# A change to a kernel

A Trainium2 kernel in raw Bass. Each change is traced through the code before it is run; then its result is given, and at the end why.

## The inputs

From the reference program:

~~~python
kernel_name = 'mk_decoder_preln_d2_seqx_r8_9673e3'
~~~

The reference program's inputs, by name, type and shape:

~~~text
x: float32 [32, 64, 256]
ctx_512: float32 [32, 64, 64]
L0_attn_Wq: float32 [256, 256]
L0_attn_Wk: float32 [256, 256]
L0_attn_Wv: float32 [256, 256]
L0_attn_Wp: float32 [256, 256]
L0_ffn_gate_w: float32 [64, 256]
L0_ffn_gu_w: float32 [64, 128, 256]
L0_ffn_dp_w: float32 [64, 256, 64]
L0_ffn_sh_gate_w: float32 [64, 256]
L0_ffn_sh_up_w: float32 [64, 256]
L0_ffn_sh_down_w: float32 [256, 64]
L0_ffn_sh_gate1_w: float32 [1, 256]
L1_attn_w_project: float32 [768, 256]
L1_attn_w_out: float32 [256, 256]
L1_xattn_Wq: float32 [2048, 256]
L1_xattn_w_kc_q: float32 [16, 128, 192]
L1_xattn_w_kc_kv: float32 [16, 128, 64]
L1_xattn_W_qr: float32 [16, 192, 64]
L1_xattn_W_kr: float32 [16, 64, 64]
L1_xattn_Wo: float32 [256, 2048]
L1_ffn_gate_w: float32 [256, 768]
L1_ffn_up_w: float32 [256, 768]
L1_ffn_down_w: float32 [768, 256]
L1_ffn_gate_scale: float32 [768]
L1_ffn_up_scale: float32 [768]
L1_ffn_down_scale: float32 [256]
~~~

## The kernel

This version passes the check below. Parts that the changes do not touch are left out, as marked.

~~~python
from collections import namedtuple
from contextlib import ExitStack
import concourse.bass as bass
from concourse import mybir
F32 = mybir.dt.float32
BF16 = mybir.dt.bfloat16
F16 = mybir.dt.float16
I32 = mybir.dt.int32
ALU = mybir.AluOpType
ACT = mybir.ActivationFunctionType
AX = mybir.AxisListType
P = 128
SEQ = 64
# ... lines 14 to 20 stand in the diff
KV = 8
CTX = 64
EXPERTS = 64
NE = EXPERTS + 2
PAIRS = NE // 2
WCOLS = 2 * DC * P + D
# ... lines 27 to 33 stand in the diff
DCQ = 192
EPS = 1e-5
ROUND = 1.5 * 2.0 ** 23
F8STEP = 1.5 * 2.0 ** 20
F8MIN = 2.0 ** -6
# ... lines 39 to 50 stand in the diff
l_q_ps l_q l_rope l_s_ps l_sub l_exp l_p l_pt_ps l_pt l_cT_ps l_cT l_o_ps
y_done out_stored
""".split()
Signals = namedtuple("Signals", SIGNALS)
STATS = (("bn", 6), ("mv", 2), ("ve", 1), ("rstd", 1), ("am", 1), ("sc", 1), ("dq", 1), ("c3", 3), ("mx", 48), ("mr", 48),
         ("rr", 48), ("rmax", 16), ("l", 32), ("rl", 32), ("m8", 8), ("nm", 1), ("sg", 1), ("a", 16), ("b", 16), ("c", 16))
Stats = namedtuple("Stats", [name for name, _ in STATS])
class Place:
    sem = last = i = None
    steps = done = u = 0
def build(nc, x_in, ctx_in, consts, maskb, l0w, router, experts, wproj, wout, wqrT, wkrT, wkcqT, wq,
          wkckv, woT, ffn_w, ffn_scale, down_scale, out):
    with ExitStack() as ctx:
# ... lines 64 to 83 stand in the diff
        cst = sb("cst", [P, C_END])
# ... lines 85 to 97 left out
        wsum = sb("wsum", [P, 16])
        wabs = wsum[:, 0:4]
# ... lines 100 to 129 stand in the diff
            at[0] += n
            return r
# ... lines 132 to 134 left out
        wout_s = region(P, DC * D).rearrange("p (c n) -> p c n", c=DC)
        fcols = 2 * DC * FFN + FC * D
# ... lines 137 to 153 stand in the diff
        wkckv_s = xT_hi[:, 0, :].bitcast(F32).rearrange("p (h n) -> p h n", h=HEADS)
# ... lines 155 to 157 left out
        def b3(ap, n):
            return ap.unsqueeze(2).broadcast_to([ap.shape[0], ap.shape[1], n])
        def rep(ap, n):
            return ap.unsqueeze(1).broadcast_to([ap.shape[0], n, ap.shape[1]])
        def g16(ap, n):
            return ap.rearrange("p (h d) -> p h d", d=n)
        @block.sync
        def _(sp):
            for free in (S.h32, S.h_lo, S.s2_done):
                sp.sem_inc(free, 2)
            sp.sem_inc(S.acc_read, 1)
            sp.dma_start(cst[:], consts).then_inc(S.const_loaded, 16)
            sp.dma_start(mraw[:], maskb).then_inc(S.const_loaded, 16)
            sp.dma_start(l0raw, l0w).then_inc(S.l0_loaded, 16)
# ... lines 172 to 181 stand in the diff
            for dst, src in ((wproj_s, wproj), (wout_s, wout), (fsc, ffn_scale), (dsc, down_scale)):
                sp.dma_start(dst, src).then_inc(S.w1_loaded, 16)
            sp.dma_start(woT_s[:, 0], woT[:, 0]).then_inc(S.woT_even, 16)
            sp.dma_start(woT_s[:, 1], woT[:, 1]).then_inc(S.woT_odd, 16)
            for m in range(2, 8):
                sp.wait_ge(S.p_an_ps, m - 1)
                sp.dma_start(woT_s[:, m % 2], woT[:, m]).then_inc((S.woT_even, S.woT_odd)[m % 2], 16)
            sp.wait_ge(S.p_an_ps, 8)
            sp.dma_start(fraw, ffn_w).then_inc(S.f_loaded, 16)
            with sp.Fori(0, BLOCKS) as nb:
                sp.wait_ge(S.y_done, nb + 1)
                sp.dma_start(out[:, bass.ds(nb * TPB, TPB), :], x[:, bass.ds(nb * TPB, TPB), :]).then_inc(S.out_stored, 16)
            sp.wait_ge(S.out_stored, 16 * BLOCKS)
        @block.tensor
        def _(pe):
# ... lines 197 to 202 left out
            pe.wait_ge(S.consts_ready, 1)
            pe.wait_ge(S.prep, 1)
            pe.matmul(psW[0][:, 0:4], ones[:], wsum[:, 0:4], start=True, stop=True).then_inc(S.sums_ps, 1)
            pe.wait_ge(S.tern_ready, 1)
            def probs_T(u, exp_done, n, out_signal):
                pe.wait_ge(exp_done, n)
                transposes(psS[u], chunks(E[u], 8)).then_inc(out_signal, 1)
            with pe.Fori(0, TILES // SLOTS) as i:
                t = [SLOTS * i + u for u in slot]
                n = [SLOTS * i + (u + 1) for u in slot]
                for u in slot:
                    pe.wait_ge(S.a_xn, n[u])
# ... lines 215 to 246 left out
                for u in slot:
                    pe.wait_ge(S.a_yn, n[u])
                    transposes(psW[u], chunks(qkv[u], 2)).then_inc(S.a_yT_ps, 1)
# ... lines 250 to 254 left out
                for u in slot:
                    pe.wait_ge(S.x_xn, n[u])
                    pe.wait_ge(S.x_kv, n[u])
                    transposes(psW[u], chunks(xn[u], 2) + chunks(E[u], 2)).then_inc(S.x_opT_ps, 1)
# ... lines 259 to 264 stand in the diff
                                last = pe.matmul(psS[u][64 * b:64 * b + 64, 512 * r:512 * r + 512],
# ... lines 266 to 268 left out
                        last.then_inc((S.x_s_ps0, S.x_s_ps1)[c], 1)
                    for u in slot:
                        probs_T(u, (S.x_exp0, S.x_exp1)[c], n[u], (S.x_pt_ps0, S.x_pt_ps1)[c])
                    for u in slot:
                        pe.wait_ge((S.x_pt0, S.x_pt1)[c], n[u])
# ... lines 274 to 280 stand in the diff
                        last.then_inc((S.x_y_ps0, S.x_y_ps1)[c], 1)
                for u in slot:
                    pe.wait_ge(S.m_xn, n[u])
                    transposes(psW[u], chunks(xn[u], 2)).then_inc(S.m_xT_ps, 1)
                for u in slot:
                    pe.wait_ge(S.m_xT, n[u])
                    for c in range(DC):
# ... lines 288 to 305 stand in the diff
                pe.wait_ge(S.rwx_ready, g + 1)
# ... lines 307 to 310 left out
                last.then_inc(S.gu_ps, 1)
# ... lines 312 to 324 stand in the diff
                expert_in(nb, 0, 0)
# ... lines 326 to 330 left out
                expert_in(nb, PAIRS - 1, 0)
# ... lines 332 to 337 stand in the diff
                if m:
# ... lines 339 to 470 left out
        def _(act):
            def copy(o, i, **kw):
                return act.activation(o, i, ACT.Copy, **kw)
            act.wait_ge(S.const_loaded, 32)
            def pt_copy(u, ps_done, n, out_signal):
                act.wait_ge(ps_done, n)
                copy(PT[u].rearrange("p m q -> p (m q)"), psS[u]).then_inc(out_signal, 1)
            def values_bd(u, src, dst):
                for b in range(2):
                    for j in range(2):
                        last = copy(dst[64 * j:64 * j + 64, b, :, j, :], src[64 * b:64 * b + 64, :, j, :])
                return last
            act.wait_ge(S.pool_init, 1)
# ... lines 484 to 505 stand in the diff
                    act.wait_ge(S.a_yT_ps, n[u])
                    copy(opT[u][:, 0:2].rearrange("p c q -> p (c q)"), psW[u][:, 0:256]).then_inc(S.a_yT, 1)
                for u in slot:
# ... lines 509 to 513 left out
                    for b in range(2):
                        for j in range(2):
                            last = copy(vbx[u][64 * j:64 * j + 64, b, :, j, :], c3[64 * b:64 * b + 64])
# ... lines 517 to 527 stand in the diff
                    act.wait_ge(S.m_xT_ps, n[u])
                    copy(opT[u][:, 0:2].rearrange("p c q -> p (c q)"), psW[u][:, 0:256]).then_inc(S.m_xT, 1)
# ... lines 530 to 534 left out
                for u in slot:
# ... lines 536 to 542 stand in the diff
                act.activation(b_sg[s], PS[:, 3 * s, :], ACT.Silu, scale=1.0 / WSCALE).then_inc(S.sg, 1)
# ... lines 544 to 550 stand in the diff
                expert_unit(nb, PAIRS - 1, 0)
            for m in range(8):
                act.wait_ge(S.p_g_ps, m + 1)
                copy(E[0][0:96, 0:256], PS[0:96, 0, 0:256]).then_inc(S.p_g, 1)
                act.wait_ge(S.p_t_ps, m + 1)
                copy(E[0][:, 256:384], PS[:, 1, 0:128]).then_inc(S.p_t, 1)
# ... lines 557 to 562 stand in the diff
                nl = [SLOTS * i + (u + 1) for u in slot]
                for u in slot:
                    act.wait_ge(S.a_xT_ps, n[u])
                    copy(opT[u][:, 0:2].rearrange("p c q -> p (c q)"), psW[u][:, 0:256]).then_inc(S.a_xT, 1)
                for u in slot:
                    act.wait_ge(S.a_qkv_ps, n[u])
                    copy(qkv[u][:, 0:D], psW[u][:, 0:D], scale=HD ** -0.5)
                    copy(qkv[u][:, D:3 * D], psW[u][:, D:3 * D]).then_inc(S.a_qkv, 1)
                for u in slot:
                    act.wait_ge(S.a_qkv, n[u])
# ... lines 573 to 582 stand in the diff
                    act.wait_ge(S.a_yT_ps, n[u])
                    copy(opT[u][:, 0:2].rearrange("p c q -> p (c q)"), psW[u][:, 0:256]).then_inc(S.a_yT, 1)
                for u in slot:
# ... lines 586 to 592 stand in the diff
                    last.then_inc(S.x_vbd, 1)
                    act.wait_ge(S.x_opT, n[u])
# ... lines 595 to 598 left out
                    act.wait_ge(S.l_q_ps, nl[u])
# ... lines 600 to 606 stand in the diff
                    act.wait_ge(S.l_cT_ps, nl[u])
                    copy(kq[u], psS[u]).then_inc(S.l_cT, 1)
                for u in slot:
                    act.wait_ge(S.m_xT_ps, n[u])
                    copy(opT[u][:, 0:2].rearrange("p c q -> p (c q)"), psW[u][:, 0:256]).then_inc(S.m_xT, 1)
# ... lines 612 to 616 left out
            with act.Fori(0, BLOCKS) as nb:
                for m in range(FC):
                    s = m % 2
                    act.wait_ge(S.gu_ps, nb * FC + (DONE_B + m + 1))
                    act.activation(b_sg[s], PS[:, 3 * s, :], ACT.Silu, scale=fsc[:, m:m + 1]).then_inc(S.sg, 1)
                    act.wait_ge(S.h32, nb * FC + (DONE_B + m + 3))
                    act.wait_ge(S.s2_done, nb * FC + (DONE_B + m + 1))
                    copy(b_hi[s], b_h[s]).then_inc(S.h_hi, 1)
        @block.gpsimd
        def _(pool):
            pool.memset(nhalf[:], -0.5)
# ... lines 628 to 638 stand in the diff
            pool.tensor_copy(mbias[:], mraw[:])
            pool.tensor_copy(ident_h[:], ident).then_inc(S.consts_ready, 1)
            pool.wait_ge(S.consts_ready, 1)
            def rsqrt(u, var, n, rstd):
                pool.wait_ge(var, n)
                pool.tensor_tensor(T[u].rstd, T[u].ve, nhalf[:], ALU.pow).then_inc(rstd, 1)
# ... lines 645 to 675 left out
            with pool.Fori(0, BLOCKS) as nb:
# ... lines 677 to 679 left out
                with pool.Fori(0, (PAIRS - 3) // 2) as j:
                    for s in range(2):
                        pool.wait_ge(S.gu_ps, nb * PAIRS + 2 * j + (s + 1))
                        spread_routing(nb, 2 * j + (s + 2), s)
                        expert_lo(nb, 2 * j + s, s)
                pool.wait_ge(S.gu_ps, nb * PAIRS + (PAIRS - 2))
                spread_routing(nb, PAIRS - 1, 0)
                expert_lo(nb, PAIRS - 3, 0)
                expert_lo(nb, PAIRS - 2, 1)
# ... lines 689 to 696 stand in the diff
                nl = [SLOTS * i + (u + 1) for u in slot]
                for u in slot:
                    rsqrt(u, S.a_var, n[u], S.a_rstd)
                for u in slot:
                    pool.wait_ge(S.a_qkT, n[u])
# ... lines 702 to 721 left out
        def _(dve):
            at = Place()
            def step(ins):
                ins.then_inc(at.sem, 1)
                at.done += 1
            def mine():
                if at.done:
                    dve.wait_ge(at.sem, (SLOTS * at.steps) * at.i + (at.steps * at.u + at.done))
                else:
                    dve.wait_ge(at.last[0], (SLOTS * at.last[1]) * at.i + at.last[1] * (at.u + 1))
# ... lines 732 to 763 left out
            def xt(t):
                return x[:, bass.ds(t, 1), :].rearrange("p a d -> p (a d)")
            def norm(t, var, rstd, xn_done=None, after=None):
                def moments(u, n, mine):
                    if after is not None:
                        dve.wait_ge(after, n)
                        dve.sem_inc(S.dve_passed, 1)
                    step(dve.bn_stats(T[u].bn, xt(t[u])))
                    mine()
                    dve.sem_inc(S.dve_passed, 1)
                    step(dve.bn_aggr(T[u].mv, T[u].bn))
                    mine()
# ... lines 776 to 782 stand in the diff
                        ins.then_inc(xn_done, 1)
                return (moments, 2), (apply, 1 if xn_done is None else 0)
            def less_max(scores, sub_done):
                def stage(u, n, mine):
# ... lines 787 to 793 stand in the diff
                    dve.wait_ge(S.m_hi, n)
                    for c in range(DC):
                        last = dve.tensor_tensor(xT_lo[:, c, bass.ds(t[u] * P, P)], opT[u][:, c], xT_hi[:, c, bass.ds(t[u] * P, P)], ALU.subtract)
                    if done is None:
                        step(last)
                    else:
                        last.then_inc(done, 1)
                return stage, 0 if done else 1
            with dve.Fori(0, TILES // SLOTS) as i:
                t = [SLOTS * i + u for u in slot]
# ... lines 804 to 810 stand in the diff
                    step(dve.reciprocal(T[u].sc, T[u].am))
# ... lines 812 to 820 stand in the diff
                    ps = g16(psW[u][:, 0:3 * D], HD)
                    Eq = E[u][:, 0:3 * D]
# ... lines 823 to 835 left out
                    step(dve.tensor_tensor(g16(Eq, HD), ps, b3(T[u].rr, HD), ALU.mult))
# ... lines 837 to 860 stand in the diff
                    mine()
# ... lines 862 to 878 left out
                def quantize_o(u, n, mine):
# ... lines 880 to 895 left out
                    dve.tensor_tensor(xt(t[u]), xt(t[u]), E[u][:, 0:D], ALU.add).then_inc(S.a_done, 1)
# ... lines 897 to 912 stand in the diff
                    dve.wait_ge(S.m_lg_ps, n)
# ... lines 914 to 923 left out
                def weigh(u, n, mine):
# ... lines 925 to 939 left out
                    mine()
# ... lines 941 to 953 stand in the diff
                dve.scalar_tensor_tensor(b_a[s], PS[:, 3 * s + 1, :], 1.0 / WSCALE, b_sg[s], ALU.mult, ALU.mult).then_inc(S.prod, 1)
# ... lines 955 to 967 stand in the diff
            dve.tensor_scalar(fexp, fexp, F8MIN, F8STEP, ALU.max, ALU.mult).then_inc(S.prep, 1)
            dve.wait_ge(S.prep, 14)
            dve.tensor_tensor(fraw, fraw, fexp, ALU.add).then_inc(S.prep, 1)
            dve.wait_ge(S.prep, 15)
            dve.tensor_tensor(fraw, fraw, fexp, ALU.subtract).then_inc(S.prep, 1)
# ... lines 973 to 975 left out
            dve.tensor_tensor(fw16, fraw, fexp, ALU.add).then_inc(S.f_ready, 1)
            with dve.Fori(0, TILES // SLOTS) as i:
                t = [SLOTS * i + u for u in slot]
                n = [SLOTS * i + (u + 1 + TILES) for u in slot]
# ... lines 980 to 986 stand in the diff
                    mine()
                    dve.wait_ge(S.a_y_ps, n)
                    dve.tensor_tensor(g16(qkv[u][:, 0:D], HD), g16(psW[u][:, 0:D], HD), b3(T[u].rl[:, 0:16], HD), ALU.mult).then_inc(S.a_yn, 1)
                def attn_o(u, n, mine):
                    dve.wait_ge(S.a_o_ps, n)
# ... lines 992 to 1002 stand in the diff
                stages(stage_steps["c"], i, n,
# ... lines 1004 to 1006 left out
            with dve.Fori(0, BLOCKS) as nb:
                for m in range(FC):
                    s = m % 2
                    dve.wait_ge(S.sg, nb * FC + (DONE_B + m + 1))
# ... lines 1011 to 1019 stand in the diff
        return np.ascontiguousarray(w.reshape(-1, 128, w.shape[1]).transpose(1, 0, 2))
# ... lines 1021 to 1037 left out
    maskb[:, SEQ:] = np.tile(np.eye(SEQ), (1, 2))
# ... lines 1039 to 1044 left out
    ew = np.zeros((P, PAIRS, WCOLS), f)
    ew[:, :, :2 * D] = gu.reshape(PAIRS, 2, 2, 64, DC, P).transpose(5, 0, 2, 4, 1, 3).reshape(P, PAIRS, 2 * D)
    ew[:, :, 2 * D:] = dp.reshape(PAIRS, 2, D, 64).transpose(1, 3, 0, 2).reshape(P, PAIRS, D)
    return dict(
        x_in=np.ascontiguousarray(a["x"].reshape(TILES, P, D).transpose(1, 0, 2)),
        ctx_in=np.ascontiguousarray(a["ctx_512"].reshape(TILES, P, CTX).transpose(1, 0, 2)),
# ... lines 1051 to 1057 stand in the diff
        wkcqT=np.ascontiguousarray(a["L1_xattn_w_kc_q"].reshape(HEADS, P, 2, 96).transpose(3, 0, 2, 1)),
# ... lines 1059 to 1078 left out
~~~

## The check

Each version is built for the chip and then run in the instruction-level simulator with its race detector on. The run must end, and the outputs must be finite and agree with the reference within bounds. A version can fail by a data race, a semaphore race, a deadlock, NaN or inf, wrong values, a read of memory that it has not written, or a refusal by the build. The simulator fills memory that was never written with NaN and refuses most reads of bytes that still belong to an earlier tile.

## Change 1, to the kernel above

~~~diff
--- before.py
+++ after.py
@@ -14,7 +14,7 @@
 D = 256
 DC = D // P
 TILES = 16
-SLOTS = 2
+SLOTS = 4
 HEADS = 16
 HD = D // HEADS
 XHD = 8
@@ -27,7 +27,6 @@
 BLOCK = 512
 BLOCKS = TILES * P // BLOCK
 TPB = BLOCK // P
-CHUNK = PAIRS * WCOLS // TILES
 WSCALE = 64.0
 FFN = 768
 FC = FFN // P
@@ -39,12 +38,12 @@
 F8OVER = 3.4028234e38 / 460.0
 C_ID, C_M16, C_M8, C_COS, C_SIN, C_DQ, C_END = 0, 128, 136, 144, 208, 272, 320
 SIGNALS = """
-x_loaded ctx_loaded const_loaded l0_loaded wchunk_loaded w_hi w_lo router_loaded woT_even woT_odd
+x_loaded ctx_loaded const_loaded l0_loaded pair_even pair_odd w_hi w_lo router_loaded woT_even woT_odd
 pool_init consts_ready prep sums_ps tern_ready
 a_var a_rstd a_xn a_xT_ps a_xT a_qkv_ps a_qkv a_vbd a_qkT_ps a_qkT a_kbd a_s_ps a_sub a_exp a_w
 a_pt_ps a_pt a_y_ps a_yn a_yT_ps a_yT a_o_ps a_done
 x_var x_rstd x_xn x_kv x_vbd x_opT_ps x_opT x_kbd x_s_ps0 x_sub0 x_exp0 x_pt_ps0 x_pt0 x_y_ps0
-x_s_ps1 x_sub1 x_exp1 x_pt_ps1 x_pt1 x_y_ps1 x_done
+x_s_ps1 x_half x_sub1 x_exp1 x_pt_ps1 x_pt1 x_y_ps1 x_done
 m_var m_rstd m_xn m_xT_ps m_xT m_hi m_lg_ps m_negmax m_exp m_done
 dve_passed pe_passed pool_passed gu_ps rwx_ready sg prod h32 h_hi h_lo s2_done acc_read
 p_loaded p_g_ps p_g p_t_ps p_t p_an_ps p_an f_loaded f_ready w1_loaded kvd_zero
@@ -64,20 +63,19 @@
         def sb(name, shape, dt=F32):
             return ctx.enter_context(nc.sbuf_tensor(name, shape, dt))
         S = Signals(*(ctx.enter_context(nc.semaphore(name)) for name in SIGNALS))
-        stage_steps = {ph: [ctx.enter_context(nc.semaphore(f"{ph}_steps{k}")) for k in range(c)] for ph, c in (("a", 18), ("c", 8))}
+        stage_steps = {ph: [ctx.enter_context(nc.semaphore(f"{ph}_steps{k}")) for k in range(c)] for ph, c in (("a", 19), ("c", 8))}
         PS = ctx.enter_context(nc.psum_tensor("PS", [P, 8, 512], F32))
-        psS = [PS[:, 4 * u:4 * u + 2, :].rearrange("p a n -> p (a n)") for u in range(SLOTS)]
-        psW = [PS[:, 4 * u + 2:4 * u + 4, :].rearrange("p a n -> p (a n)") for u in range(SLOTS)]
+        psS = psW = [PS[:, 2 * u:2 * u + 2, :].rearrange("p a n -> p (a n)") for u in range(SLOTS)]
         x = sb("x", [P, TILES, D])
         ctxs = sb("ctxs", [P, TILES, CTX])
         wreg = sb("wreg", [P, PAIRS * WCOLS])
-        w_hi = wreg[:, 0:PAIRS * WCOLS // 2].bitcast(F16)
-        w_lo = wreg[:, PAIRS * WCOLS // 2:].bitcast(F16)
+        w_hi = wreg[:].bitcast(F16)
+        w_lo = w_hi[:, WCOLS:]
         xT_hi = sb("xT_hi", [P, DC, TILES * P], F16)
         xT_lo = sb("xT_lo", [P, DC, TILES * P], F16)
         rw_hi = sb("rw_hi", [P, TILES, NE], F16)
         rw_lo = sb("rw_lo", [P, TILES, NE], F16)
-        wstage = sb("wstage", [P, CHUNK])
+        wstage = sb("wstage", [P, 2, WCOLS])
         tern = sb("tern", [P, DC, 3 * D], BF16)
         ternp = sb("ternp", [P, DC, D])
         rout = sb("rout", [P, DC, EXPERTS + 1])
@@ -100,30 +98,42 @@
         wmul = wsum[:, 4:8]
         wdq = wsum[:, 8:11]
         slot = range(SLOTS)
-        xn = [sb(f"xn{u}", [P, D]) for u in slot]
-        qi = [sb(f"qi{u}", [P, D], BF16) for u in slot]
-        qiT = [sb(f"qiT{u}", [P, DC, P], BF16) for u in slot]
-        qkv = [sb(f"qkv{u}", [P, 3 * D]) for u in slot]
-        opT = [sb(f"opT{u}", [P, 4, P]) for u in slot]
-        kbd = [sb(f"kbd{u}", [P, 2, 2, 8, SEQ]) for u in slot]
-        PT = [kbd[u][:, 0].rearrange("p b h s -> p (b h s)").rearrange("p (m q) -> p m q", q=P) for u in slot]
-        kq = [kbd[u][:, 1].rearrange("p b h s -> p (b h s)") for u in slot]
-        E = [sb(f"E{u}", [P, HEADS * SEQ]) for u in slot]
-        vbd = [sb(f"vbd{u}", [P, 2, 8, 2, HD]) for u in slot]
-        vbx = [sb(f"vbx{u}", [P, 2, KV, 2, XHD]) for u in slot]
-        st = [sb(f"st{u}", [P, 352]) for u in slot]
+        end = [PAIRS * WCOLS]
+        def per_slot(name, n):
+            parts = []
+            for u in slot:
+                if u < 2:
+                    parts.append(sb(f"{name}{u}", [P, n])[:])
+                else:
+                    end[0] -= n
+                    parts.append(wreg[:, end[0]:end[0] + n])
+            return parts
+        xn = per_slot("xn", D)
+        qi = [r.bitcast(BF16) for r in per_slot("qi", D // 2)]
+        qiT = [r.bitcast(BF16).rearrange("p (c q) -> p c q", c=DC) for r in per_slot("qiT", DC * P // 2)]
+        qkv = per_slot("qkv", 3 * D)
+        opT = [r.rearrange("p (c q) -> p c q", c=4) for r in per_slot("opT", 4 * P)]
+        kbd_flat = per_slot("kbd", 4 * 8 * SEQ)
+        kbd = [r.rearrange("p (c b h s) -> p c b h s", c=2, b=2, h=8) for r in kbd_flat]
+        PT = [r[:, 0:2 * 8 * SEQ].rearrange("p (m q) -> p m q", q=P) for r in kbd_flat]
+        kq = [r[:, 2 * 8 * SEQ:] for r in kbd_flat]
+        E = per_slot("E", HEADS * SEQ)
+        vbd_flat = per_slot("vbd", 2 * 8 * 2 * HD)
+        vbx_flat = per_slot("vbx", 2 * KV * 2 * XHD)
+        vbd = [r.rearrange("p (b m j d) -> p b m j d", b=2, m=8, j=2) for r in vbd_flat]
+        vbx = [r.rearrange("p (b m j d) -> p b m j d", b=2, m=KV, j=2) for r in vbx_flat]
+        st = per_slot("st", sum(n for _, n in STATS))
         def stat(u):
             ends = [sum(n for _, n in STATS[:k + 1]) for k in range(len(STATS))]
             return Stats(*(st[u][:, end - n:end] for end, (_, n) in zip(ends, STATS)))
         T = [stat(u) for u in slot]
-        kflat = [kbd[u][:].rearrange("p c b h s -> p (c b h s)") for u in slot]
-        b_sg = [kflat[u][:, 0:512] for u in slot]
-        b_a = [kflat[u][:, 512:1024] for u in slot]
-        b_h = [kflat[u][:, 1024:1536] for u in slot]
-        b_hi = [kflat[u][:, 1536:1792].bitcast(F16) for u in slot]
-        b_lo = [kflat[u][:, 1792:2048].bitcast(F16) for u in slot]
-        b_rw = [qkv[u][:, 0:512].bitcast(F16).rearrange("p (k a c) -> p k a c", k=2, a=TPB) for u in slot]
-        l0raw = w_lo[:, 0:4 * DC * D * 2].bitcast(F32).rearrange("p (m c n) -> p m c n", m=4, c=DC)
+        b_sg = [r[:, 0:512] for r in kbd_flat]
+        b_a = [r[:, 512:1024] for r in kbd_flat]
+        b_h = [r[:, 1024:1536] for r in kbd_flat]
+        b_hi = [r[:, 1536:1792].bitcast(F16) for r in kbd_flat]
+        b_lo = [r[:, 1792:2048].bitcast(F16) for r in kbd_flat]
+        b_rw = [r[:, 0:512].bitcast(F16).rearrange("p (k a c) -> p k a c", k=2, a=TPB) for r in qkv]
+        l0raw = wreg[:, 0:4 * DC * D].rearrange("p (m c n) -> p m c n", m=4, c=DC)
         at = [0]
         def region(parts, n):
             r = wreg[0:parts, at[0]:at[0] + n]
@@ -137,17 +147,18 @@
         fw16 = region(P, fcols // 2).bitcast(F16)
         fsc = region(P, 2 * FC)
         dsc = region(P, D)
+        kvd = [region(P, 512).rearrange("p (k b n) -> p k b n", k=2, b=2) for _ in slot]
+        assert at[0] <= end[0], (at[0], end[0])
         mark = at[0]
         wqrT_s = region(64, HEADS * DCQ).rearrange("p (h n) -> p h n", h=HEADS)
         wkrT_s = region(64, HEADS * CTX).rearrange("p (h n) -> p h n", h=HEADS)
         wkcqT_s = region(96, HEADS * 2 * P).rearrange("p (h c n) -> p h c n", h=HEADS, c=2)
         wq_s = region(P, HEADS * D).rearrange("p (h n) -> p h n", h=HEADS)
         assert at[0] <= PAIRS * WCOLS, at[0]
-        kvd = [region(P, 512).rearrange("p (k b n) -> p k b n", k=2, b=2) for _ in slot]
-        assert at[0] <= PAIRS * WCOLS, at[0]
         at[0] = mark
         fraw = region(P, fcols)
         fexp = region(P, fcols)
+        assert at[0] <= PAIRS * WCOLS, at[0]
         fw_g = fw16[:, 0:DC * FFN].rearrange("p (c n) -> p c n", c=DC)
         fw_u = fw16[:, DC * FFN:2 * DC * FFN].rearrange("p (c n) -> p c n", c=DC)
         fw_d = fw16[:, 2 * DC * FFN:].rearrange("p (m n) -> p m n", m=FC)
@@ -172,10 +183,14 @@
             sp.dma_start(x[:], x_in).then_inc(S.x_loaded, 16)
             sp.dma_start(ctxs[:], ctx_in).then_inc(S.ctx_loaded, 16)
             sp.dma_start(rout[:], router).then_inc(S.router_loaded, 16)
-            sp.dma_start(wstage[:], experts[:, 0, :]).then_inc(S.wchunk_loaded, 16)
-            with sp.Fori(0, TILES - 1) as t:
-                sp.wait_ge(S.w_lo, t + 1)
-                sp.dma_start(wstage[:], experts[:, t + 1, :]).then_inc(S.wchunk_loaded, 16)
+            for p in range(2):
+                sp.dma_start(wstage[:, p], experts[:, p, :]).then_inc((S.pair_even, S.pair_odd)[p], 16)
+            with sp.Fori(0, (PAIRS - 3) // 2) as j:
+                for s in range(2):
+                    sp.wait_ge(S.w_lo, 2 * j + (s + 1))
+                    sp.dma_start(wstage[:, s], experts[:, bass.ds(2 * j + (s + 2), 1), :].rearrange("p a n -> p (a n)")).then_inc((S.pair_even, S.pair_odd)[s], 16)
+            sp.wait_ge(S.w_lo, PAIRS - 2)
+            sp.dma_start(wstage[:, 0], experts[:, PAIRS - 1, :]).then_inc(S.pair_even, 16)
             sp.wait_ge(S.s2_done, 2 + BLOCKS * PAIRS)
             for dst, src in ((wqrT_s, wqrT), (wkrT_s, wkrT), (wkcqT_s, wkcqT), (wq_s, wq), (wkckv_s, wkckv)):
                 sp.dma_start(dst, src).then_inc(S.p_loaded, 16)
@@ -259,6 +274,8 @@
                 for c in range(DC):
                     for u in slot:
                         pe.wait_ge(S.x_kbd, n[u])
+                        if c:
+                            pe.wait_ge(S.x_half, n[u])
                         pe.sem_inc(S.pe_passed, 1)
                         for b in range(2):
                             for r in range(2):
@@ -274,7 +291,7 @@
                         pe.wait_ge(S.x_vbd, n[u])
                         for m in range(8):
                             for b in range(2):
-                                last = pe.matmul(psW[u][64 * b:64 * b + 64, P * c + 16 * m:P * c + 16 * m + 16],
+                                last = pe.matmul(psW[u][64 * b:64 * b + 64, 16 * m:16 * m + 16],
                                                  PT[u][:, m, 64 * b:64 * b + 64],
                                                  vbx[u][:, b, 4 * c + m // 2].rearrange("p j d -> p (j d)"),
                                                  start=True, stop=True)
@@ -288,18 +305,19 @@
                         last = pe.matmul(psW[u][:, 512:512 + EXPERTS + 1], opT[u][:, c], rout[:, c], start=(c == 0), stop=(c == DC - 1))
                     last.then_inc(S.m_lg_ps, 1)
             pe.wait_ge(S.m_done, TILES)
-            pe.wait_ge(S.w_lo, TILES)
-            pe.wait_ge(S.w_hi, TILES)
             pe.wait_ge(S.pool_init, 1)
             acc = [PS[:, 6 + k // 2, 256 * (k % 2):256 * (k % 2) + 256] for k in range(TPB)]
             def expert_in(nb, p, s):
                 g = nb * PAIRS + p
+                if isinstance(nb, int):
+                    pe.wait_ge(S.w_hi, p + 1)
+                    pe.wait_ge(S.w_lo, p + 1)
                 pe.wait_ge(S.h32, g + 1)
                 for h in range(2):
                     o = PS[:, 3 * s + h, :]
                     k = 0
                     for c in range(DC):
-                        w = p * WCOLS + (h * DC + c) * P
+                        w = p * (2 * WCOLS) + (h * DC + c) * P
                         for wt, xt in ((w_hi, xT_hi), (w_hi, xT_lo), (w_lo, xT_hi)):
                             pe.matmul(o, wt[:, bass.ds(w, P)], xt[:, c, bass.ds(nb * BLOCK, BLOCK)], start=(k == 0), stop=(k == 5))
                             k += 1
@@ -312,13 +330,13 @@
             def expert_out(nb, p, s):
                 pe.wait_ge(S.h_lo, nb * PAIRS + p + 3)
                 pe.wait_ge(S.h_hi, nb * PAIRS + p + 1)
-                w = p * WCOLS + 2 * DC * P
+                w = p * (2 * WCOLS) + 2 * DC * P
                 for tb in range(TPB):
                     for h, wt in ((b_hi, w_hi), (b_hi, w_lo), (b_lo, w_hi)):
                         last = pe.matmul(acc[tb], h[s][:, tb * P:tb * P + P], wt[:, bass.ds(w, D)],
                                          start=False, stop=False, skip_group_check=True)
                 last.then_inc(S.s2_done, 1)
-            with pe.Fori(0, BLOCKS) as nb:
+            def experts_block(nb):
                 pe.wait_ge(S.acc_read, nb + 1)
                 for k in range(2):
                     pe.matmul(PS[:, 6 + k, :], zeros[:, 0:P], zeros[:], start=True, stop=True, skip_group_check=True)
@@ -332,6 +350,9 @@
                 expert_out(nb, PAIRS - 3, 0)
                 expert_out(nb, PAIRS - 2, 1)
                 expert_out(nb, PAIRS - 1, 0)
+            experts_block(0)
+            with pe.Fori(1, BLOCKS) as nb:
+                experts_block(nb)
             pe.wait_ge(S.acc_read, BLOCKS + 1)
             pe.wait_ge(S.p_loaded, 16 * 5)
             for m in range(8):
@@ -484,22 +505,18 @@
             with act.Fori(0, TILES // SLOTS) as i:
                 t = [SLOTS * i + u for u in slot]
                 n = [SLOTS * i + (u + 1) for u in slot]
-                def split_hi(u):
-                    act.wait_ge(S.wchunk_loaded, SLOTS * 16 * i + 16 * (u + 1))
-                    copy(w_hi[:, bass.ds(t[u] * CHUNK, CHUNK)], wstage[:], scale=WSCALE).then_inc(S.w_hi, 1)
                 for u in slot:
                     act.wait_ge(S.a_xT_ps, n[u])
-                    copy(qiT[u][:].rearrange("p c q -> p (c q)"), psW[u].bitcast(BF16)[:, 0:DC * P]).then_inc(S.a_xT, 1)
+                    copy(qiT[u].rearrange("p c q -> p (c q)"), psW[u].bitcast(BF16)[:, 0:DC * P]).then_inc(S.a_xT, 1)
                 for u in slot:
                     act.wait_ge(S.a_qkv, n[u])
                     v = qkv[u][:, 2 * D:3 * D].rearrange("p (m j d) -> p m j d", j=2, d=HD)
                     values_bd(u, v, vbd[u]).then_inc(S.a_vbd, 1)
                     act.wait_ge(S.a_qkT_ps, n[u])
-                    copy(opT[u][:].rearrange("p c q -> p (c q)"), psW[u][:, 0:512]).then_inc(S.a_qkT, 1)
+                    copy(opT[u].rearrange("p c q -> p (c q)"), psW[u][:, 0:512]).then_inc(S.a_qkT, 1)
                 for u in slot:
                     act.wait_ge(S.a_sub, n[u])
-                    act.activation(E[u][:], E[u][:], ACT.Exp).then_inc(S.a_exp, 1)
-                split_hi(0)
+                    act.activation(E[u], E[u], ACT.Exp).then_inc(S.a_exp, 1)
                 for u in slot:
                     pt_copy(u, S.a_pt_ps, n[u], S.a_pt)
                 for u in slot:
@@ -517,11 +534,11 @@
                     last.then_inc(S.x_vbd, 1)
                 for u in slot:
                     act.wait_ge(S.x_opT_ps, n[u])
-                    copy(opT[u][:].rearrange("p c q -> p (c q)"), psW[u][:, 0:512]).then_inc(S.x_opT, 1)
+                    copy(opT[u].rearrange("p c q -> p (c q)"), psW[u][:, 0:512]).then_inc(S.x_opT, 1)
                 for c in range(DC):
                     for u in slot:
                         act.wait_ge((S.x_sub0, S.x_sub1)[c], n[u])
-                        act.activation(E[u][:], E[u][:], ACT.Exp).then_inc((S.x_exp0, S.x_exp1)[c], 1)
+                        act.activation(E[u], E[u], ACT.Exp).then_inc((S.x_exp0, S.x_exp1)[c], 1)
                     for u in slot:
                         pt_copy(u, (S.x_pt_ps0, S.x_pt_ps1)[c], n[u], (S.x_pt0, S.x_pt1)[c])
                 for u in slot:
@@ -536,7 +553,9 @@
                     act.wait_ge(S.m_negmax, n[u])
                     act.activation(E[u][:, 128:128 + EXPERTS], E[u][:, 0:EXPERTS], ACT.Exp, bias=T[u].nm)
                     act.activation(T[u].sg, E[u][:, EXPERTS:EXPERTS + 1], ACT.Exp, scale=-1.0).then_inc(S.m_exp, 1)
-                split_hi(1)
+            def split_hi(p, s):
+                act.wait_ge((S.pair_even, S.pair_odd)[s], 8 * (p - s) + 16)
+                copy(w_hi[:, bass.ds(p * (2 * WCOLS), WCOLS)], wstage[:, s], scale=WSCALE).then_inc(S.w_hi, 1)
             def expert_unit(nb, p, s):
                 g = nb * PAIRS + p
                 act.wait_ge(S.gu_ps, g + 1)
@@ -544,7 +563,17 @@
                 act.wait_ge(S.h32, g + 3)
                 act.wait_ge(S.s2_done, g + 1)
                 copy(b_hi[s], b_h[s]).then_inc(S.h_hi, 1)
-            with act.Fori(0, BLOCKS) as nb:
+            act.wait_ge(S.m_done, TILES)
+            split_hi(0, 0)
+            split_hi(1, 1)
+            with act.Fori(0, (PAIRS - 3) // 2) as j:
+                for s in range(2):
+                    split_hi(2 * j + (s + 2), s)
+                    expert_unit(0, 2 * j + s, s)
+            split_hi(PAIRS - 1, 0)
+            for p in range(PAIRS - 3, PAIRS):
+                expert_unit(0, p, p % 2)
+            with act.Fori(1, BLOCKS) as nb:
                 with act.Fori(0, (PAIRS - 1) // 2) as j:
                     for s in range(2):
                         expert_unit(nb, 2 * j + s, s)
@@ -557,6 +586,7 @@
                 act.wait_ge(S.p_an_ps, m + 1)
                 copy(A_w[:, :, P * m:P * m + P], PS[:, 2, 0:256].rearrange("p (c n) -> p c n", c=DC))
                 copy(N_w[:, m], PS[:, 3, 0:D]).then_inc(S.p_an, 1)
+            act.wait_ge(S.kvd_zero, 2 * SLOTS - 2)
             with act.Fori(0, TILES // SLOTS) as i:
                 t = [SLOTS * i + u for u in slot]
                 n = [SLOTS * i + (u + 1 + TILES) for u in slot]
@@ -573,10 +603,10 @@
                     v = qkv[u][:, 2 * D:3 * D].rearrange("p (m j d) -> p m j d", j=2, d=HD)
                     values_bd(u, v, vbd[u]).then_inc(S.a_vbd, 1)
                     act.wait_ge(S.a_qkT_ps, n[u])
-                    copy(opT[u][:].rearrange("p c q -> p (c q)"), psW[u][:, 0:512]).then_inc(S.a_qkT, 1)
+                    copy(opT[u].rearrange("p c q -> p (c q)"), psW[u][:, 0:512]).then_inc(S.a_qkT, 1)
                 for u in slot:
                     act.wait_ge(S.a_sub, n[u])
-                    act.activation(E[u][:], E[u][:], ACT.Exp).then_inc(S.a_exp, 1)
+                    act.activation(E[u], E[u], ACT.Exp).then_inc(S.a_exp, 1)
                 for u in slot:
                     pt_copy(u, S.a_pt_ps, n[u], S.a_pt)
                 for u in slot:
@@ -586,7 +616,6 @@
                     act.wait_ge(S.x_opT_ps, n[u])
                     copy(opT[u][:, 0:3].rearrange("p c q -> p (c q)"), psW[u][:, 0:384]).then_inc(S.x_opT, 1)
                 for u in slot:
-                    act.wait_ge(S.kvd_zero, 1)
                     for b in range(2):
                         for j in range(2):
                             last = copy(kvd[u][64 * j:64 * j + 64, 1, b, 64 * j:64 * j + 64], E[u][64 * b:64 * b + 64, 0:64])
@@ -600,7 +629,7 @@
                     copy(kq[u], psS[u]).then_inc(S.l_q, 1)
                 for u in slot:
                     act.wait_ge(S.l_sub, nl[u])
-                    act.activation(E[u][:], E[u][:], ACT.Exp).then_inc(S.l_exp, 1)
+                    act.activation(E[u], E[u], ACT.Exp).then_inc(S.l_exp, 1)
                 for u in slot:
                     pt_copy(u, S.l_pt_ps, nl[u], S.l_pt)
                 for u in slot:
@@ -628,11 +657,10 @@
             pool.memset(zeros[:], 0.0)
             pool.memset(ones[:], 1.0)
             for u in slot:
-                pool.memset(vbd[u][:], 0.0)
-                pool.memset(vbx[u][:], 0.0)
+                pool.memset(vbd_flat[u], 0.0)
+                pool.memset(vbx_flat[u], 0.0)
             pool.memset(rw_hi[:], 0.0)
-            last = pool.memset(rw_lo[:], 0.0)
-            last.then_inc(S.pool_init, 1)
+            pool.memset(rw_lo[:], 0.0).then_inc(S.pool_init, 1)
             pool.wait_ge(S.pool_init, 1)
             pool.wait_ge(S.const_loaded, 32)
             pool.tensor_copy(ident_b[:], ident)
@@ -689,8 +717,10 @@
                 expert_lo(nb, PAIRS - 1, 0)
             pool.wait_ge(S.acc_read, BLOCKS + 1)
             for u in slot:
-                last = pool.memset(kvd[u], 0.0)
-            last.then_inc(S.kvd_zero, 1)
+                pool.memset(kvd[u], 0.0).then_inc(S.kvd_zero, 1)
+            pool.wait_ge(S.f_ready, 1)
+            for u in range(2, SLOTS):
+                pool.memset(vbd_flat[u], 0.0).then_inc(S.kvd_zero, 1)
             with pool.Fori(0, TILES // SLOTS) as i:
                 t = [SLOTS * i + u for u in slot]
                 n = [SLOTS * i + (u + 1 + TILES) for u in slot]
@@ -776,7 +806,7 @@
                     dve.tensor_scalar(T[u].ve, T[u].mv[:, 1:2], EPS, None, ALU.add).then_inc(var, 1)
                 def apply(u, n, mine):
                     dve.wait_ge(rstd, n)
-                    ins = dve.tensor_scalar(xn[u][:], xt(t[u]), T[u].mv[:, 0:1], T[u].rstd, ALU.subtract, ALU.mult)
+                    ins = dve.tensor_scalar(xn[u], xt(t[u]), T[u].mv[:, 0:1], T[u].rstd, ALU.subtract, ALU.mult)
                     if xn_done is None:
                         step(ins)
                     else:
@@ -787,7 +817,7 @@
                     dve.wait_ge(scores[0], scores[1][u])
                     step(dve.tensor_reduce(T[u].rmax, g16(psS[u], SEQ), AX.X, ALU.max))
                     mine()
-                    dve.tensor_tensor(g16(E[u][:], SEQ), g16(psS[u], SEQ), b3(T[u].rmax, SEQ), ALU.subtract).then_inc(sub_done, 1)
+                    dve.tensor_tensor(g16(E[u], SEQ), g16(psS[u], SEQ), b3(T[u].rmax, SEQ), ALU.subtract).then_inc(sub_done, 1)
                 return stage, 1
             def split_x(t, done):
                 def stage(u, n, mine):
@@ -804,7 +834,7 @@
                 n = [SLOTS * i + (u + 1) for u in slot]
                 def quantize_x(u, n, mine):
                     mine()
-                    step(dve.tensor_reduce(T[u].am, xn[u][:], AX.X, ALU.max, apply_absolute_value=True))
+                    step(dve.tensor_reduce(T[u].am, xn[u], AX.X, ALU.max, apply_absolute_value=True))
                     mine()
                     step(dve.tensor_scalar(T[u].am, T[u].am, EPS, None, ALU.max))
                     mine()
@@ -812,9 +842,9 @@
                     mine()
                     step(dve.tensor_scalar(T[u].sc, T[u].sc, 127.0, None, ALU.mult))
                     mine()
-                    step(dve.tensor_scalar(E[u][:, 0:D], xn[u][:], T[u].sc, ROUND, ALU.mult, ALU.add))
-                    mine()
-                    dve.tensor_scalar(qi[u][:], E[u][:, 0:D], ROUND, None, ALU.subtract).then_inc(S.a_xn, 1)
+                    step(dve.tensor_scalar(E[u][:, 0:D], xn[u], T[u].sc, ROUND, ALU.mult, ALU.add))
+                    mine()
+                    dve.tensor_scalar(qi[u], E[u][:, 0:D], ROUND, None, ALU.subtract).then_inc(S.a_xn, 1)
                     step(dve.tensor_scalar(T[u].c3, wdq, T[u].am, None, ALU.mult))
                 def quantize_qkv(u, n, mine):
                     w3 = [ap.rearrange("p (a h) -> p a h", a=3) for ap in (T[u].mx, T[u].mr, T[u].rr)]
@@ -837,24 +867,17 @@
                     mine()
                     step(dve.tensor_scalar(Eq, Eq, ROUND, ROUND, ALU.add, ALU.subtract))
                     mine()
-                    dve.tensor_tensor(g16(qkv[u][:], HD), g16(Eq, HD), b3(T[u].mx, HD), ALU.mult).then_inc(S.a_qkv, 1)
+                    dve.tensor_tensor(g16(qkv[u], HD), g16(Eq, HD), b3(T[u].mx, HD), ALU.mult).then_inc(S.a_qkv, 1)
                 def quantize_probs(u, n, mine):
                     dve.wait_ge(S.a_exp, n)
-                    step(dve.tensor_reduce(T[u].l[:, 0:16], g16(E[u][:], SEQ), AX.X, ALU.add))
-                    mine()
-                    step(dve.tensor_scalar(E[u][:], E[u][:], 127.0, ROUND, ALU.mult, ALU.add))
-                    mine()
-                    dve.tensor_scalar(E[u][:], E[u][:], ROUND, None, ALU.subtract).then_inc(S.a_w, 1)
+                    step(dve.tensor_reduce(T[u].l[:, 0:16], g16(E[u], SEQ), AX.X, ALU.add))
+                    mine()
+                    step(dve.tensor_scalar(E[u], E[u], 127.0, ROUND, ALU.mult, ALU.add))
+                    mine()
+                    dve.tensor_scalar(E[u], E[u], ROUND, None, ALU.subtract).then_inc(S.a_w, 1)
                     step(dve.tensor_scalar(T[u].l[:, 0:16], T[u].l[:, 0:16], 127.0, None, ALU.mult))
                     mine()
                     step(dve.reciprocal(T[u].rl[:, 0:16], T[u].l[:, 0:16]))
-                def split_lo(u):
-                    def stage(slot_, n_, mine):
-                        if slot_ == u:
-                            dve.wait_ge(S.w_hi, n_)
-                            dve.scalar_tensor_tensor(w_lo[:, bass.ds(t[u] * CHUNK, CHUNK)], wstage[:], WSCALE, w_hi[:, bass.ds(t[u] * CHUNK, CHUNK)],
-                                                     ALU.mult, ALU.subtract).then_inc(S.w_lo, 1)
-                    return stage
                 def quantize_y(u, n, mine):
                     s = T[u]
                     ps = g16(psW[u][:, 0:D], HD)
@@ -897,16 +920,22 @@
                 def cross_sum(c):
                     def stage(u, n, mine):
                         dve.wait_ge((S.x_exp0, S.x_exp1)[c], n)
-                        step(dve.tensor_reduce(T[u].l[:, 16 * c:16 * c + 16], g16(E[u][:], SEQ), AX.X, ALU.add))
+                        step(dve.tensor_reduce(T[u].l[:, 16 * c:16 * c + 16], g16(E[u], SEQ), AX.X, ALU.add))
                     return stage
-                def cross_out(u, n, mine):
-                    mine()
-                    step(dve.reciprocal(T[u].rl, T[u].l))
-                    mine()
-                    dve.wait_ge(S.x_y_ps1, n)
-                    step(dve.tensor_tensor(g16(E[u][:, 0:D], XHD), g16(psW[u][:, 0:D], XHD), b3(T[u].rl, XHD), ALU.mult))
-                    mine()
-                    dve.tensor_tensor(xt(t[u]), xt(t[u]), E[u][:, 0:D], ALU.add).then_inc(S.x_done, 1)
+                def cross_half(c):
+                    def stage(u, n, mine):
+                        mine()
+                        step(dve.reciprocal(T[u].rl[:, 16 * c:16 * c + 16], T[u].l[:, 16 * c:16 * c + 16]))
+                        mine()
+                        dve.wait_ge((S.x_y_ps0, S.x_y_ps1)[c], n)
+                        o = dve.tensor_tensor(g16(qkv[u][:, P * c:P * c + P], XHD), g16(psW[u][:, 0:P], XHD), b3(T[u].rl[:, 16 * c:16 * c + 16], XHD), ALU.mult)
+                        if c == 0:
+                            o.then_inc(S.x_half, 1)
+                        else:
+                            step(o)
+                            mine()
+                            dve.tensor_tensor(xt(t[u]), xt(t[u]), qkv[u][:, 0:D], ALU.add).then_inc(S.x_done, 1)
+                    return stage, 1 + c
                 def route(u, n, mine):
                     s = T[u]
                     lg, ex, rep8, sel = E[u][:, 0:64], E[u][:, 128:192], E[u][:, 256:320], E[u][:, 320:384]
@@ -941,13 +970,18 @@
                     dve.tensor_tensor(row[1], E[u][:, 128:193], row[0], ALU.subtract).then_inc(S.m_done, 1)
                 stages(stage_steps["a"], i, n,
                        *norm(t, S.a_var, S.a_rstd), (quantize_x, 6), (quantize_qkv, 8), less_max((S.a_s_ps, n), S.a_sub), (quantize_probs, 4),
-                       (split_lo(0), 0), (quantize_y, 8), (quantize_o, 7),
+                       (quantize_y, 8), (quantize_o, 7),
                        *norm(t, S.x_var, S.x_rstd, S.x_xn, S.a_done),
-                       less_max((S.x_s_ps0, n), S.x_sub0), (cross_sum(0), 1), less_max((S.x_s_ps1, n), S.x_sub1), (cross_sum(1), 1), (cross_out, 2),
-                       *norm(t, S.m_var, S.m_rstd, S.m_xn, S.x_done), split_x(t, None), (route, 4), (weigh, 7), (split_lo(1), 0))
+                       less_max((S.x_s_ps0, n), S.x_sub0), (cross_sum(0), 1), cross_half(0), less_max((S.x_s_ps1, n), S.x_sub1), (cross_sum(1), 1), cross_half(1),
+                       *norm(t, S.m_var, S.m_rstd, S.m_xn, S.x_done), split_x(t, None), (route, 4), (weigh, 7))
             acc = PS[:, 6:8, :].rearrange("p a n -> p (a n)")
             def rows(nb):
                 return x[:, bass.ds(nb * TPB, TPB), :].rearrange("p a d -> p (a d)")
+            def split_lo(p, s):
+                w = p * (2 * WCOLS)
+                dve.wait_ge(S.w_hi, p + 1)
+                dve.scalar_tensor_tensor(w_lo[:, bass.ds(w, WCOLS)], wstage[:, s], WSCALE, w_hi[:, bass.ds(w, WCOLS)],
+                                         ALU.mult, ALU.subtract).then_inc(S.w_lo, 1)
             def expert_unit(nb, p, s):
                 g = nb * PAIRS + p
                 dve.wait_ge(S.sg, g + 1)
@@ -955,13 +989,25 @@
                 dve.wait_ge(S.prod, g + 1)
                 dve.wait_ge(S.h_lo, g + 1)
                 dve.tensor_tensor(b_h[s], PS[:, 3 * s + 2, :], b_a[s], ALU.mult).then_inc(S.h32, 1)
-            with dve.Fori(0, BLOCKS) as nb:
+            def add_block(nb):
+                dve.wait_ge(S.s2_done, nb * PAIRS + (PAIRS + 2))
+                dve.scalar_tensor_tensor(rows(nb), acc, 1.0 / WSCALE, rows(nb), ALU.mult, ALU.add).then_inc(S.acc_read, 1)
+            split_lo(0, 0)
+            split_lo(1, 1)
+            with dve.Fori(0, (PAIRS - 3) // 2) as j:
+                for s in range(2):
+                    split_lo(2 * j + (s + 2), s)
+                    expert_unit(0, 2 * j + s, s)
+            split_lo(PAIRS - 1, 0)
+            for p in range(PAIRS - 3, PAIRS):
+                expert_unit(0, p, p % 2)
+            add_block(0)
+            with dve.Fori(1, BLOCKS) as nb:
                 with dve.Fori(0, (PAIRS - 1) // 2) as j:
                     for s in range(2):
                         expert_unit(nb, 2 * j + s, s)
                 expert_unit(nb, PAIRS - 1, 0)
-                dve.wait_ge(S.s2_done, nb * PAIRS + (PAIRS + 2))
-                dve.scalar_tensor_tensor(rows(nb), acc, 1.0 / WSCALE, rows(nb), ALU.mult, ALU.add).then_inc(S.acc_read, 1)
+                add_block(nb)
             dve.wait_ge(S.f_loaded, 16)
             dve.tensor_scalar(fexp.bitcast(I32), fraw.bitcast(I32), 0x7F800000, None, ALU.bitwise_and).then_inc(S.prep, 1)
             dve.wait_ge(S.prep, 13)
@@ -980,7 +1026,7 @@
                 nl = [SLOTS * i + (u + 1) for u in slot]
                 def sums(u, n, mine):
                     dve.wait_ge(S.a_exp, n)
-                    step(dve.tensor_reduce(T[u].l[:, 0:16], g16(E[u][:], SEQ), AX.X, ALU.add))
+                    step(dve.tensor_reduce(T[u].l[:, 0:16], g16(E[u], SEQ), AX.X, ALU.add))
                     mine()
                     step(dve.reciprocal(T[u].rl[:, 0:16], T[u].l[:, 0:16]))
                 def attn_y(u, n, mine):
@@ -992,11 +1038,11 @@
                     dve.tensor_tensor(xt(t[u]), xt(t[u]), psW[u][:, 512:768], ALU.add).then_inc(S.a_done, 1)
                 def latent_probs(u, n, mine):
                     dve.wait_ge(S.l_exp, nl[u])
-                    step(dve.tensor_reduce(T[u].l[:, 0:16], g16(E[u][:], SEQ), AX.X, ALU.add))
+                    step(dve.tensor_reduce(T[u].l[:, 0:16], g16(E[u], SEQ), AX.X, ALU.add))
                     mine()
                     step(dve.reciprocal(T[u].rl[:, 0:16], T[u].l[:, 0:16]))
                     mine()
-                    dve.tensor_tensor(g16(E[u][:], SEQ), g16(E[u][:], SEQ), b3(T[u].rl[:, 0:16], SEQ), ALU.mult).then_inc(S.l_p, 1)
+                    dve.tensor_tensor(g16(E[u], SEQ), g16(E[u], SEQ), b3(T[u].rl[:, 0:16], SEQ), ALU.mult).then_inc(S.l_p, 1)
                 def latent_o(u, n, mine):
                     dve.wait_ge(S.l_o_ps, nl[u])
                     dve.tensor_tensor(xt(t[u]), xt(t[u]), psW[u][:, 512:768], ALU.add).then_inc(S.x_done, 1)
@@ -1011,9 +1057,9 @@
                     dve.wait_ge(S.h_lo, nb * FC + (DONE_B + m + 1))
                     dve.scalar_tensor_tensor(b_h[s], PS[:, 3 * s + 1, :], fsc[:, FC + m:FC + m + 1], b_sg[s], ALU.mult, ALU.mult).then_inc(S.h32, 1)
                 dve.wait_ge(S.s2_done, nb * FC + (DONE_B + FC + 2))
-                dve.tensor_tensor(E[0][:].rearrange("p (a d) -> p a d", d=D), acc.rearrange("p (a d) -> p a d", d=D), rep(dsc, TPB), ALU.mult).then_inc(S.acc_read, 1)
+                dve.tensor_tensor(E[0].rearrange("p (a d) -> p a d", d=D), acc.rearrange("p (a d) -> p a d", d=D), rep(dsc, TPB), ALU.mult).then_inc(S.acc_read, 1)
                 dve.wait_ge(S.acc_read, nb + (BLOCKS + 2))
-                dve.tensor_tensor(rows(nb), rows(nb), E[0][:], ALU.add).then_inc(S.y_done, 1)
+                dve.tensor_tensor(rows(nb), rows(nb), E[0], ALU.add).then_inc(S.y_done, 1)
 def _layouts(a):
     import numpy as np
     def rows128(w):
@@ -1051,7 +1097,7 @@
         consts=consts, maskb=maskb,
         l0w=np.ascontiguousarray(np.stack([rows128(a[f"L0_attn_{k}"].T) for k in ("Wq", "Wk", "Wv", "Wp")], axis=1)),
         router=rows128(np.concatenate([a["L0_ffn_gate_w"], a["L0_ffn_sh_gate1_w"]]).T),
-        experts=ew.reshape(P, TILES, CHUNK),
+        experts=ew,
         wproj=rows128(a["L1_attn_w_project"].T), wout=rows128(a["L1_attn_w_out"].T),
         wqrT=np.ascontiguousarray(a["L1_xattn_W_qr"].transpose(2, 0, 1)),
         wkrT=np.ascontiguousarray(a["L1_xattn_W_kr"].transpose(2, 0, 1)),
~~~

### Trace

1. The hunks, in order.
- `SLOTS` goes 2 to 4 and `CHUNK` goes. Signals `pair_even`, `pair_odd` and `x_half` are new, and the "a" step semaphores go 18 to 19.
- PSUM: `psS = psW`, two banks per slot.
- `w_hi` and `w_lo` interleave per pair. `wstage` becomes [P, 2, 768].
- `per_slot` puts slots 2 and 3 at the tail of `wreg`. `l0raw` moves to `wreg[0:2048]`, and `kvd` moves below `mark`.
- SP streams expert pairs through two stages.
- PE: `x_half` wait, y at columns 0:128, per-pair waits in block 0, block 0 peeled.
- ACT and DVE: splits move after the tile loop, block 0 peeled, `cross_out` becomes `cross_half(c)`.
- Pool: `kvd_zero` counts each memset, and `vbd` of slots 2 and 3 is cleared again. `experts` is passed unreshaped.

2. Tail layout. `PAIRS*WCOLS` = 33*768 = 25344 words. STATS sums to 298. One slot takes 256+128+128+768+512+2048+1024+512+256+298 = 5930 words, two take 11860, so `end[0]` = 13484. Going down: xn 25088 and 24832, qkv from 23552 and 22784, kbd 19712 and 17664, E 16640 and 15616, vbd 15104 and 14592, vbx 14336 and 14080, st 13782 and 13484. Some lower regions are in left-out lines; `assert at[0] <= end[0]` guards them. Visible sizes are wout 512, fw16 2304, fsc 12, dsc 256, kvd 2048; about 4096 for A_w and N_w plus 1536 for wproj would give about 10764. The temporary weights add 3072+1024+4096+4096 = 12288, near 23052, under 25344. SBUF does not grow: `st` shrinks and `wstage` goes 1584 to 1536.

3. Does `l0raw` meet slots 2 and 3 or the experts? It ends at word 2048, far below 13484. The first `w_hi` write follows `act.wait_ge(S.m_done, TILES)`, long after the ternary weights are made.

4. Interleave bounds. In f16 units pair p has hi at 1536p to 1536p+767, lo at the next 768. For p = 32 hi is 49152 to 49919 and lo ends at 50688, the width of the bitcast. `w_lo` is 49920 wide and its last slice ends at 49152+768 = 49920. PE uses the same stride `p * (2 * WCOLS)`.

5. Do expert weights overwrite live slot bytes? Pairs from 17 on land on slots 2 and 3. ACT waits `m_done` 16, DVE's `split_lo` waits `w_hi`. `b_*` and `b_rw` use only s in {0, 1}, which are separate tensors. No live reader of slots 2 and 3 is printed there.

6. Streaming counts. SP loads pairs 0 and 1; j = 0..14 loads pairs 2..31; then pair 32. Waits: pair 2 needs `w_lo` 1, pair 3 needs 2, pair 17 (j=7, s=1) needs 16, pair 32 needs 31, meaning pair 30 in stage 0 is consumed. `w_lo` of p follows `w_hi >= p + 1`, so ACT's read is over too. ACT waits 8*(p-s)+16: p=0 16, p=2 32, p=3 on odd 32, p=32 272 = 17*16. The next DMA on each semaphore is issued only after the earlier full count was consumed, so two in-flight DMAs never share one, the hazard the Trainium skill's DMA page (DMA: Bandwidth & Descriptors) describes.

7. Can the peeled block deadlock? ACT runs split 0, 1, 2, unit 0, split 3, unit 1. DVE has the same order. Split 2 needs DMA 2, which needs only `w_lo` 1 from `split_lo(0)`, issued first. A split p+2 depends on split p, never on unit p. PE waits `w_hi` and `w_lo` at p+1, both supplied before unit p. The tail runs units 30, 31, 32 with s 0, 1, 0. Closed.

8. Merged PSUM in layer 0. Qkv and the transposes are copied out (`a_qkv`, `a_qkT`) before scores, which need `a_kbd`. Probabilities' transpose follows `a_w`, hence DVE's score reads. y follows `a_pt`. The printed waits form a chain, though some PE lines are left out.

9. Cross attention. Scores 0 fill both banks, are read by `less_max`, then exp, transpose, `x_pt0`, and y0 in columns 0:128. Scores 1 would overwrite y0; `pe.wait_ge(S.x_half, n[u])` closes that, since `x_half` fires on DVE's read. y1 reuses 0:128 after `x_pt1`. PE's order (all slots scores, transposes, y) matches DVE's stages sum 0, half 0, `less_max` 1, so nothing waits in a circle. `PT` overwrites kbd half 0 only; pass 1 would read half 1, though the operand line is left out.

10. `cross_half` writes `qkv[:, 0:256]`. Its last use was the transpose of yn, ordered before `a_done`. Is the first half ordered before the final add on DVE? `mine()` waits on the later second product; DVE is a strict FIFO with a drain between operations. The earlier `cross_out` covered `cross_sum(0)` by waiting on `cross_sum(1)` in the same manner.

11. Step semaphores: nonzero stages are 8 up to `quantize_o`, then moments, max, sum, half, max, sum, half (15), then moments, split_x, route, weigh: 19. Half 0 steps once, half 1 twice, matching `1 + c`.

12. Phase change to experts. Slot 3 owns banks 6 and 7, which PE zeroes after `m_done` 16 and `acc_read`. All layer-0 readers precede `m_done`.

13. Layer 1 on slots 2 and 3. The fexp and fraw scratch overlaps kbd, E, vbd, st. DVE writes st only after its own fw16 instruction and after slot 0's waited step. Pool clears vbd after `f_ready`. `fraw` is loaded after `p_an_ps` 8, so PE has finished with wq_s. `kvd_zero` reaches 4+2 = 6 = `2 * SLOTS - 2`, awaited by ACT before any `values_bd`. `kvd` bytes are below `mark`, so no scratch DMA hits them, and its memset follows `acc_read` 5.

14. Merged banks in layer 1: attention follows the same chain. `l_q`, `l_s`, `l_pt`, `l_cT` use `psS`, each copied before the next, while `psW[512:768]` takes the last product. Whether the left-out PE lines hold anything in `psW` while filling `psS` cannot be seen. The preparation reads banks 2 and 3; the earlier slot 0 `psW` was those banks and needed the same wait.

15. Weighing. No fault follows from printed lines. The riskiest new access is scores 1 over y0, closed by `pe.wait_ge(S.x_half, n[u])`; next is slot memory in `wreg`, closed by `m_done`, `f_ready` and `kvd_zero`. The remaining doubt is a PSUM conflict in the unseen latent phase. The forecast is that the version passes.

Verdict before the run: it passes the check (chance of passing: 76 in 100).

### Result

The version failed with a data race.

~~~text
RaceCondition: Single-core race (core 0)
READ(ctxs) without proper synchronization with prior op WRITE(ctxs) that updates ctx_loaded to 16, but this READ only waited on ctx_loaded >= 0. The prior op is SDMA packets on HWDGE queue of SP (qSPDynamicHW) engines 0,1,2,3,4,5,6,7,8,9,10,11,12,13,14,15 (#4 on engine 0).
Prior Instruction I-60 :  SP DMACopy out=[dt.float32@ctxs_set:[[1024, 128], [1, 1024]]] in=[dt.float32@ctx_in_dram_set:[[1024, 128], [1, 1024]]] queue=qSPDynamicHW mode=Copy oob_is_err=True cce_op=AluOpType.bypass single_packet=False ant_dge_precooked=True  update:S[ctx_loaded]+=16
Current Instruction I-2349 : ACT Activation out=[dt.float32@E0_set:[[1024, 128], [1, 256]]] in=[dt.float32@ctxs_set:R[Activation_tmp_2347][[1024, 128], [8, 8], [0, 4], [1, 8]], 0, 1, 0] func=ActivationFunctionType.Copy  update:S[x_kv]++1
~~~

## Trying a fix

ACT's copy from `ctxs` into `E0`, which raises `x_kv`, has no ordering behind SP's `ctxs` DMA; `ctx_loaded` reaches 16, but the read waited on 0. Before the change, `split_hi(0)` ran on ACT before the cross-attention stage and waited `wchunk_loaded` at 16. SP issued that chunk after `ctxs` and `rout` in its queue, and the Trainium skill's page DMA: Bandwidth & Descriptors makes a semaphore write land after that engine's earlier writes. So this wait also covered `ctxs`. The change moved the splits behind the tile loop and lost it. ACT needs `ctx_loaded` at 16; before its loop one wait serves every slot, including the `vbx` copies. The PE read of `rout` likely leaned on the same cover, so it gets `router_loaded`.

~~~diff
--- before.py
+++ after.py
@@ -220,4 +220,5 @@
             pe.matmul(psW[0][:, 0:4], ones[:], wsum[:, 0:4], start=True, stop=True).then_inc(S.sums_ps, 1)
             pe.wait_ge(S.tern_ready, 1)
+            pe.wait_ge(S.router_loaded, 16)
             def probs_T(u, exp_done, n, out_signal):
                 pe.wait_ge(exp_done, n)
@@ -503,4 +504,5 @@
                 return last
             act.wait_ge(S.pool_init, 1)
+            act.wait_ge(S.ctx_loaded, 16)
             with act.Fori(0, TILES // SLOTS) as i:
                 t = [SLOTS * i + u for u in slot]
~~~

Each semaphore gets one increment of 16 from its own DMA, and SP issues both DMAs before any of its own waits, so neither new wait can deadlock. All later `ctxs` reads by ACT and `rout` reads by PE then follow full completion. No space or count changes. The remaining risk is a second fault that this early stop hid, in the merged PSUM banks, the slots placed in `wreg` or the latent phase. Chance of passing: 73 in 100.

The patched version passed the check.

The run confirms that `act.wait_ge(S.ctx_loaded, 16)` orders the reported read; the patched version was not run on a chip. It cures the fault. `router_loaded` rests, as the try said, on a guess at left-out lines, and no run tested it alone.

## Why change 1 failed

The `ctxs` load and the first chunk's load both span 128 partitions, so each uses all 16 SDMA engines, and the full 16 of the later one covered the earlier on every engine. The protection before the change was real, though indirect. For `rout` it reached PE through `m_xT`, which ACT raised after `split_hi(0)`.

On a chip the read is likewise unordered and could be stale. The load's early issue makes that unlikely in time; not run.

The trace in hindsight. Step 3 treated the moved `split_hi` only as a writer of `w_hi`. Step 6 counted only the new streaming waits. No step listed what the removed `act.wait_ge(S.wchunk_loaded, SLOTS * 16 * i + 16 * (u + 1))` had ordered besides `wstage`. The SP block prints the `ctxs` and `rout` loads just before the first chunk, and no printed consumer awaits `ctx_loaded` or `router_loaded`. That made the removed wait suspect before the run, though the `ctxs` read itself stands in left-out lines.

Step 10 need not lean on "a strict FIFO with a drain": its `mine()`, which waits on the later second product, orders the first half too. The Trainium skill's VectorE page says the DRAIN does not make a same-engine read-after-write safe. The first half of `qkv` is ordered before the final add by that wait, and also through `x_half`, awaited by PE before scores 1, whose `x_s_ps1` DVE then awaits.

To carry over. When a wait on a late DMA of a queue is removed or moved, list every earlier load on that queue whose readers had no wait of their own, and check that each read is still ordered after its load, by a wait of its own or by another chain of waits. On a sync or scalar queue, with no wait between the two, the full count of a later DMA covers an earlier load only if the later DMA runs on every engine that the earlier one used.
